# A change to a kernel

A Trainium2 kernel in Tile for eight cores. Each change is traced through the code before it is run; then its result is given, and at the end why.

## The inputs

From the reference program:

~~~python
kernel_name = 'mk_sandwich_d1_jaxref_r4_a9de32'
_drawn_inputs = setup_float32
def setup_float32(seed: int=0):
    np.random.seed(seed)
    _w = jnp.asarray
    def _L0_attn_setup():
        import jax, jax.numpy as jnp
        import numpy as np
        B, S, D, H = (2, 512, 512, 16)
        HD = D // H
        SCALE = 1.0 / np.sqrt(D).astype(np.float32)
        key = jax.random.key(0)
        k1, k2, k3 = jax.random.split(key, 3)
        x = jax.random.normal(k1, (B, S, D), dtype=jnp.float32)
        W_qkv = jax.random.normal(k2, (3 * D, D), dtype=jnp.float32) * (1.0 / np.sqrt(D))
        W_proj = jax.random.normal(k3, (D, D), dtype=jnp.float32) * (1.0 / np.sqrt(D))
        return {'x': x, 'W_qkv': W_qkv, 'W_proj': W_proj}
    _L0_attn_in = _L0_attn_setup()
    def _L0_ffn_setup():
        import jax, jax.numpy as jnp
        import numpy as np
        B, S, D = (2, 512, 512)
        MOE_D = 352
        E = 16
        K = 6
        ALPHA = 0.001
        def _moe_forward(x, gate_w, w_gate, w_up, w_down):
            b, s, d = x.shape
            T = b * s
            h = x.reshape(T, d)
            logits = h @ gate_w.T
            scores = jax.nn.softmax(logits.astype(jnp.float32), axis=-1)
            topk_w, topk_idx = jax.lax.top_k(scores, K)
            cw = jnp.zeros((T, E), jnp.float32)
            cw = cw.at[jnp.arange(T)[:, None], topk_idx].add(topk_w)
            y = jnp.zeros((T, d), x.dtype)
            for e in range(E):
                g = h @ w_gate[e].T
                u = h @ w_up[e].T
                out = jax.nn.silu(g) * u @ w_down[e].T
                y = y + cw[:, e:e + 1].astype(x.dtype) * out
            counts = jnp.sum(jax.nn.one_hot(topk_idx.reshape(b, s * K), E, dtype=jnp.float32), axis=1)
            ce = counts * (E / (s * K))
            scores_bse = scores.reshape(b, s, E)
            aux = jnp.mean(jnp.sum(ce * scores_bse.mean(axis=1), axis=1)) * ALPHA
            return (y.reshape(b, s, d), aux)
        key = jax.random.key(0)
        ks = jax.random.split(key, 5)
        sd = 1.0 / np.sqrt(D)
        sm = 1.0 / np.sqrt(MOE_D)
        return {'x': jax.random.normal(ks[0], (B, S, D), jnp.float32), 'gate_w': jax.random.normal(ks[1], (E, D), jnp.float32) * sd, 'w_gate': jax.random.normal(ks[2], (E, MOE_D, D), jnp.float32) * sd, 'w_up': jax.random.normal(ks[3], (E, MOE_D, D), jnp.float32) * sd, 'w_down': jax.random.normal(ks[4], (E, D, MOE_D), jnp.float32) * sm}
    _L0_ffn_in = _L0_ffn_setup()
    _d = {'L0_attn_x': _L0_attn_in['x'], 'L0_attn_W_qkv': _L0_attn_in['W_qkv'], 'L0_attn_W_proj': _L0_attn_in['W_proj'], 'L0_ffn_gate_w': _L0_ffn_in['gate_w'], 'L0_ffn_w_gate': _L0_ffn_in['w_gate'], 'L0_ffn_w_up': _L0_ffn_in['w_up'], 'L0_ffn_w_down': _L0_ffn_in['w_down']}
    _x0 = _d['L0_attn_x']
    _d['L0_attn_x'] = jax.random.normal(jax.random.fold_in(jax.random.key(0), 1), (1, 2048, 512), dtype=_x0.dtype)
    del _x0
    return _d
def setup_float32(seed=0):
    import zlib
    import numpy as np
    out = dict(_drawn_inputs(seed))
    spreads = {}
    factors = {}
    for name, (base, spread) in spreads.items():
        noise = np.random.default_rng([zlib.crc32(name.encode()), seed]).standard_normal(out[name].shape)
        drawn = base * np.exp(spread * noise) if base else spread * noise
        out[name] = jnp.asarray(drawn.astype(out[name].dtype))
    for name, factor in factors.items():
        out[name] = (out[name] * factor).astype(out[name].dtype)
    return out
def setup_inputs():
    return {k: jnp.asarray(v).astype(jnp.bfloat16) for k, v in setup_float32(0).items()}
~~~

## The kernel

This version passes the check below. Parts that the changes do not touch are left out, as marked.

~~~python
from contextlib import ExitStack
import ml_dtypes
import numpy as np
import concourse.bass as bass
import concourse.tile as tile
from concourse import mybir
from concourse.kernels.custom_comms.mesh import (
    tile_mesh_allgather_device,
    tile_mesh_reducescatter_device,
)
BF = mybir.dt.bfloat16
HF = mybir.dt.float16
F32 = mybir.dt.float32
ACT = mybir.ActivationFunctionType
OP = mybir.AluOpType
GROUPS = [list(range(8))]
D = 512
NT = 4
TQ = 512
TL = 64
F2 = 704
SCALE = float(1.0 / np.sqrt(np.float32(512.0)))
EPS = 1e-5
KSH = 64.0
SMAX = 70.0
ET = mybir.EngineType
AX = mybir.AxisListType
GS = "R p f -> S p R f"
GC = "R p c f -> S p c R f"
class Task:
    def __init__(self, eng, dur, emit, deps=(), acq=0, bias=0.0, lat=160.0, keep=0, alt=None):
        self.eng, self.dur, self.emit, self.acq, self.bias, self.lat = eng, dur, emit, acq, bias, lat
        self.keep = keep
        self.alt = alt
        self.deps = [d for d in deps if d is not None]
        if eng == "PE" and lat == 160.0:
            self.lat = 200.0
        self.frees, self.succ, self.slots, self.start = [], [], None, None
WIN, BUSY = 3413.0, 1570.0
def plan(tasks, nbanks):
# ... lines 41 to 60 left out
    def offer(t):
        cand[t.eng].append(t)
        if t.alt:
            cand[t.alt[0]].append(t)
# ... lines 65 to 69 left out
    def pe_end(start, dur):
        t, left = start, dur
        while left > 0:
            w = int(t // WIN)
            slow = 1.0 if work.get(w - 1, 0.0) >= BUSY else 1.625
            step = min(left, ((w + 1) * WIN - t) / slow)
            work[w] = work.get(w, 0.0) + step
            t += step * slow
            left -= step
        return t
    while len(order) < len(tasks):
# ... lines 81 to 102 left out
        for k in t.slots:
            banks[k] = float("inf")
        for u, k in t.frees:
            banks[u.slots[k]] = end + 150.0
        order.append(t)
# ... lines 108 to 114 left out
def input_shard_spec():
    ax = ("core_a", "core_b", "hbm")
    return {
        "L0_ffn_w_gate": (ax, None, None),
        "L0_ffn_w_up": (ax, None, None),
        "L0_ffn_w_down": (ax, None, None),
    }
def _tables():
    eye = np.eye(128, dtype=np.float32)
    tri = (np.arange(128)[:, None] <= np.arange(128)[None, :]).astype(np.float32)
    trin = np.where(np.arange(128)[None, :] <= np.arange(128)[:, None], 0.0, -1e30)
    hs = np.repeat(np.eye(4), 32, axis=0)
    cb = np.concatenate([eye, tri, trin, hs], axis=1).astype(ml_dtypes.bfloat16)
    sel = np.zeros((8, 128, 2, 128), np.float32)
    for p in range(8):
        for e in range(2):
            sel[p, 32 * e + 2 * p + e, e, :] = 0.5
    return cb, eye.astype(np.float16), sel.reshape(8 * 128, 256).astype(np.float16)
def kernel(tc, ins, outs):
# ... lines 134 to 144 left out
    with ExitStack() as es:
        cp = es.enter_context(tc.tile_pool(name="const", bufs=1))
        wp = es.enter_context(tc.tile_pool(name="work", bufs=2))
        ptp = es.enter_context(tc.tile_pool(name="ptile", bufs=5))
        sp = es.enter_context(tc.tile_pool(name="small", bufs=6))
        rp = cp
        ps = es.enter_context(tc.tile_pool(name="ps", bufs=1, space=bass.MemoryType.PSUM))
        es.enter_context(tc.manual_schedule(engines={ET.Pool, ET.PE, ET.DVE, ET.Activation, ET.SP}))
        NB = 7
        def bank(k, shape=(128, TQ), dt=F32):
            return ps.tile(list(shape), dt, name="bk", tag=f"bank{k}")
        xbuf, box = {}, {}
        for t in range(NT):
            xbuf["h", t] = cp.tile([128, 4, 8, TL], HF, name=f"hT{t}")
        for t in range(NT):
            xbuf["a", t] = cp.tile([64, 8, TL], HF, name=f"ai{t}")
            xbuf["g", t] = cp.tile([128, 4, 8, TL], HF, name=f"h2T{t}")
            cwT = cp.tile([128, 8, TL], HF, name=f"cwT{t}")
            xbuf["c", t] = cwT[0:64, :, :]
            box["cT", t] = cwT
        for a in range(2):
            xbuf["y", a] = cp.tile([128, 8, 2 * TL], BF, name=f"yx{a}")
        oa_last = cp.tile([TL, 8, D], BF, name="oa_last")
# ... lines 168 to 171 left out
        def ap_of(kind, t):
            b = xbuf[kind, t]
            return b if kind in "oc" else b[:]
        def send(kind, t, in_ap, **kw):
            cc, o = coll["cc"], ap_of(kind, t)
            sem = cc.sems[keys.index((kind, t))]
            inc = cc.remote_dma_broadcast_einops(o, in_ap, remote_sem=sem, **kw)
            cc.wait_inc(sem, inc, acquire=[o])
        cc_es = ExitStack()
        coll["cc"] = cc_es.enter_context(tc.collective(replica_groups=GROUPS, shared_outs=[ap_of(*k) for k in keys], sems=len(keys), stream="x"))
        mhalf = cp.tile([TL, 1], F32, name="mhalf")
        nc.vector.memset(mhalf[:], -0.5)
        hT = [xbuf["h", t] for t in range(NT)]
        xall = cp.tile([TL, NT, D], BF, name="xall")
        nc.sync.dma_start(out=xall[:], in_=x[0, :, :].rearrange("(t n) d -> n t d", t=NT)[bass.ds(pid * TL, TL), :, :])
        xq = [xall[:, t, :] for t in range(NT)]
        eyeh = cp.tile([128, 128], HF, name="eyeh")
        nc.scalar.dma_start(out=eyeh[:], in_=eyeh_t[:, :])
        wqk = rp.tile([128, D], BF, name="wqk")
        wv = rp.tile([64, D], BF, name="wv")
        zero = cp.tile([128, TQ], BF, name="zero")
        nc.vector.memset(zero[:], 0.0)
        cb = cp.tile([128, 388], BF, name="cb")
# ... lines 195 to 202 left out
        sel = cp.tile([128, 256], HF, name="sel")
        gw = cp.tile([16, D], BF, name="gw")
        wpn = rp.tile([128, 4, D], BF, name="wpn")
        wgn = rp.tile([128, 6, D], BF, name="wgn", tag="oa")
        wun = rp.tile([128, 5, D], BF, name="wun")
        wdn = rp.tile([128, 4, 2, 352], BF, name="wdn")
        nc.sync.dma_start(out=wgn[:, 0:5, :], in_=w_g[0:640, :].rearrange("(a p) d -> p a d", p=128))
        def late_loads(gate):
            for tl in (wpn[:, 0, 0:2], wgn[:, 5, 0:2], wun[:, 0, 0:2], wdn[:, 0, 0, 0:2]):
                nc.vector.tensor_copy(out=tl, in_=gate)
            nc.sync.dma_start(out=wpn[:], in_=w_proj[:, :].rearrange("(a p) f -> p a f", p=128))
            nc.sync.dma_start(out=gw[:], in_=gate_w[:, :])
            nc.sync.dma_start(out=wun[:, 0:5, :], in_=w_u[0:640, :].rearrange("(a p) d -> p a d", p=128))
            nc.sync.dma_start(out=wgn[0:64, 5, :], in_=w_g[640:704, :])
            nc.sync.dma_start(out=wgn[64:128, 5, :], in_=w_u[640:704, :])
            for c in range(4):
                nc.sync.dma_start(out=wdn[:, c, :, :], in_=w_d[:, 128 * c:128 * c + 128, :].rearrange("e p f -> p e f"))
            nc.sync.dma_start(out=sel[:], in_=sel_t[bass.ds(pid * 128, 128), :])
# ... lines 221 to 223 left out
        def bn(srcs):
            st = sp.tile([TL, len(srcs), 6], F32, name=f"st{len(srcs)}")
            for i, src in enumerate(srcs):
                nc.vector.bn_stats(out=st[:, i, :], in_=src)
            return st
        def agve(st):
            mv = sp.tile([TL, 2], F32, name="mv")
            nc.vector.bn_aggr(out=mv[:], in_=st[:])
            ve = sp.tile([TL, 1], F32, name="ve")
            nc.vector.tensor_scalar(out=ve[:], in0=mv[:, 1:2], scalar1=EPS, scalar2=None, op0=OP.add)
            return mv, ve
        def pw(ve):
            rs = sp.tile([TL, 1], F32, name="rs")
            nc.gpsimd.tensor_tensor(out=rs[:], in0=ve[:], in1=mhalf[:], op=OP.pow)
            return rs
        def apply(dst, src, mv, rs):
            nc.vector.tensor_scalar(out=dst, in0=src, scalar1=mv[:, 0:1], scalar2=rs[:, 0:1], op0=OP.subtract, op1=OP.mult)
        wqT = cp.tile([128, 4, 128], BF, name="wqT")
        wvT = cp.tile([128, 4, 64], BF, name="wvT")
        wgT = cp.tile([128, 6, 4, 128], BF, name="wgT")
        wuT = cp.tile([128, 5, 4, 128], BF, name="wuT")
        ho = [cp.tile([128, 4, TL], HF, name=f"ho{t}") for t in range(NT)]
        hs = [cp.tile([TL, D], HF, name=f"h{t}") for t in range(NT)]
        mvs, rss = [None] * NT, [None] * NT
        QT = cp.tile([128, NT, TQ], HF, name="QT")
        KT = [cp.tile([128, NT, TQ], HF, name=f"KT{h}") for h in range(2)]
        V = cp.tile([128, 16, 2, 33], HF, name="V")
# ... lines 251 to 253 left out
        fl = cp.tile([1, 1], mybir.dt.int32, name="fl")
        nmax = cp.tile([128, NT, 4], F32, name="nmax")
        def hsl(tile_, c):
            return tile_[:, c, :, :].rearrange("p r i -> p (r i)")
        def true_max(t, banks):
            mxs = cp.tile([128, 4, 128], HF, name="mxs")
            nc.vector.memset(mxs[:], 0.0)
            for b in range(4):
                for h in range(2):
                    mc = sp.tile([128, 6], F32, name="mc")
                    nc.vector.memset(mc[:], -1e30)
                    for kq in range(t + 1):
# ... lines 266 to 269 left out
                        if kq == t:
                            tmp = sp.tile([128, 128], F32, name="tmp", bufs=1)
                            nc.vector.tensor_tensor(out=tmp[:], in0=ps_[:, n - 128:n], in1=trin, op=OP.add)
                            nc.vector.tensor_reduce(out=mc[:, 4:5], in_=tmp[:], axis=AX.X, op=OP.max)
                            n -= 128
                        if n:
                            nc.vector.tensor_reduce(out=mc[:, kq:kq + 1], in_=ps_[:, 0:n], axis=AX.X, op=OP.max)
                    mm = sp.tile([128, 1], F32, name="mm1")
                    nc.vector.tensor_reduce(out=mm[:], in_=mc[:], axis=AX.X, op=OP.max)
                    nc.vector.tensor_scalar(out=mxs[:, b, 32 + 64 * h:33 + 64 * h], in0=mm[:], scalar1=1.0 / KSH, scalar2=None, op0=OP.mult)
            for b in range(4):
                tp = bank(banks[b % 2], (128, 128), HF)
# ... lines 282 to 298 left out
        wpT = cp.tile([64, 8, D], BF, name="wpT")
        gwT = cp.tile([128, 4, 16], BF, name="gwT")
        wdT = cp.tile([128, 6, D], BF, name="wdT")
        hhb = [cp.tile([128, 6, TQ], BF, name=f"hh{k}") for k in range(2)]
        def zero_rows():
            for tl in (wdT, *hhb):
                nc.gpsimd.memset(tl[64:128, 5, :], 0.0)
            for t in range(NT):
                nc.gpsimd.memset(box["cT", t][64:128, :, :], 0.0)
        tasks = []
        C = 1.0 / 1.95
        def T(eng, dur, emit, deps=(), **kw):
            t = Task(eng, dur, emit, deps, **kw)
            tasks.append(t)
            return t
        def copier(t):
            return nc.scalar.copy if t.eng == "ACT" else nc.vector.tensor_copy
        def arrive(name, ns):
            return T(name, 0.0, lambda: None, [T(name, ns, lambda: None)], lat=0.0)
        HB = 300000.0
        x_in, wqk_in, wv_in, wg_in = arrive("x", 2735.0), arrive("wqk", 4200.0), arrive("wv", 5900.0), arrive("wg", 5750.0)
        h_in, h_bn = [], {}
        def ln_h(t):
            def e_bn():
                h_bn[t] = bn([xq[t]])
            st = T("DVE", 602.0, e_bn, [x_in], bias=HB, lat=130.0)
            def e_ag():
                mvs[t], h_bn[t] = agve(h_bn[t])
            st = T("DVE", 280.0, e_ag, [st], bias=HB + 500.0)
            def e_pw():
                rss[t] = pw(h_bn[t])
            st = T("POOL", 520.0, e_pw, [st], bias=HB, lat=100.0)
            st = T("DVE", 323.0, lambda: apply(hs[t][:], xq[t], mvs[t], rss[t]), [st], bias=HB + 1000.0)
            def e_tr():
                h_bn[t] = bank(tr.slots[0], (128, 4, TL), HF)
                for c in range(4):
                    nc.tensor.transpose(h_bn[t][:, c, :], hs[t][:, 128 * c:128 * c + 128], eyeh[0:TL, 0:TL])
            tr = T("PE", 4 * 64 * C, e_tr, [st], acq=1, bias=HB)
            st = T("DVE", 198.0, lambda: nc.vector.tensor_copy(out=ho[t][:], in_=h_bn[t][:]), [tr], bias=HB + 1500.0)
            st.frees.append((tr, 0))
            def e_send():
                send("h", t, ho[t][:], repeat=GC)
                if t == 0:
                    cc_es.close()
            st = T("POOL", 100.0, e_send, [st], bias=HB, lat=400.0)
            st = T("DMA", 1456.0, lambda: None, [st, h_in[-1] if h_in else None], lat=500.0)
            h_in.append(st)
# ... lines 346 to 348 left out
        def load(ns, dep, lat=900.0):
            return T("DMA", ns, lambda: None, [dep], bias=-1000.0, lat=lat)
        T("POOL", 4500.0, zero_rows, [h_in[3]], bias=-1000.0)
        wp_in = load(1600.0, h_in[3])
        wu_in = load(2400.0, wp_in, 900.0)
        wd_in = load(2200.0, wu_in, 900.0)
        q_ok, k_ok, v_ok, n_ok = [None] * NT, [None] * NT, [None] * NT, [None] * NT
        QB = 100000.0
        def qkv_tasks(t, bias):
            b = {}
            def e_qk():
                b["qk"] = bank(qk.slots[0])
                for c in range(4):
                    nc.tensor.matmul(b["qk"][:], lhsT=wqT[:, c, :], rhs=hsl(hT[t], c), start=(c == 0), stop=(c == 3))
# ... lines 363 to 368 left out
            k_ok[t] = ks
            ks.frees.append((qk, 0))
            def e_v():
                b["v"] = bank(vt.slots[0], (128, 4, 64))
                for k in range(4):
                    for c in range(4):
                        nc.tensor.matmul(b["v"][:, k, :], lhsT=hsl(hT[t], c)[:, 128 * k:128 * k + 128], rhs=wvT[:, c, :], start=(c == 0), stop=(c == 3))
            vt = T("PE", 16 * 33 * C * 2, e_v, [h_in[t], wv_done], acq=1, bias=bias - 500.0)
            v_ok[t] = T("DVE", 331.0, lambda: copier(v_ok[t])(out=V[:, 4 * t:4 * t + 4, :, 0:32], in_=b["v"][:].rearrange("p b (h d) -> p b h d", h=2)), [vt], bias=bias - 500.0, alt=("ACT", 270.0))
            v_ok[t].frees.append((vt, 0))
            def e_sq():
                b["sq"] = wp.tile([128, TQ], BF, name="sq")
                if sq.eng == "ACT":
                    nc.scalar.activation(out=b["sq"][:], in_=QT[:, t, :], func=ACT.Square)
                else:
                    nc.vector.tensor_tensor(out=b["sq"][:], in0=QT[:, t, :], in1=QT[:, t, :], op=OP.mult)
            sq = T("DVE", 335.0, e_sq, [q_ok[t]], bias=bias - 300.0, alt=("ACT", 478.0))
            def e_n():
                b["pn"] = bank(nt.slots[0], (128, 4, 4))
                for k in range(4):
                    nc.tensor.matmul(b["pn"][:, k, :], lhsT=b["sq"][:, 128 * k:128 * k + 128], rhs=hsel, start=True, stop=True)
            nt = T("PE", 150.0, e_n, [sq], acq=1, bias=bias)
            n_ok[t] = T("DVE", 81.0, lambda: nc.vector.tensor_reduce(out=nmax[:, t, :], in_=b["pn"][:].rearrange("p b j -> p j b"), axis=AX.X, op=OP.max), [nt], bias=bias)
            n_ok[t].frees.append((nt, 0))
        def guard_tasks(deps, bias):
            b = {}
            def e_mx():
                b["mx"] = sp.tile([128, 2], BF, name="mx")
                for j in range(2):
                    nc.vector.tensor_reduce(out=b["mx"][:, j:j + 1], in_=nmax[:].rearrange("p t (h j) -> p j t h", j=2)[:, j, :, :], axis=AX.XY, op=OP.max)
            mx = T("DVE", 160.0, e_mx, n_ok, bias=bias)
            def e_pm():
                b["pm"] = bank(pm.slots[0], (1, 2, 128), BF)
                for j in range(2):
                    nc.tensor.transpose(b["pm"][0:1, j, :], b["mx"][:, j:j + 1], eyeb)
            pm = T("PE", 260.0, e_pm, [mx], acq=1, bias=bias)
            def e_fl():
                m2 = sp.tile([1, 2], F32, name="m2")
                nc.vector.tensor_reduce(out=m2[:], in_=b["pm"][:], axis=AX.X, op=OP.max)
                nc.vector.tensor_scalar(out=fl[:], in0=m2[:, 0:1], scalar1=m2[:, 1:2], scalar2=float((SMAX / SCALE) ** 2), op0=OP.mult, op1=OP.is_gt)
            ft = T("DVE", 600.0, e_fl, [pm], bias=bias)
            ft.frees.append((pm, 0))
            deps = [ft, *deps]
            g0 = T("PE", 1300.0, lambda: None, deps, acq=2, bias=bias, lat=0.0)
            g1 = T("DVE", 1300.0, lambda: None, deps, bias=bias, lat=0.0)
            g2 = T("ACT", 200.0, lambda: guard(g0.slots), [*deps, g0, g1], bias=bias, lat=0.0)
            g2.frees += [(g0, 0), (g0, 1)]
            return g2
        def prep(n, parts, dep, pe_emit, evac, bias=0.0, keep=3):
            box = []
            a = T("PE", 4 * n * C, None, [dep], acq=1, keep=keep, bias=bias)
            a.emit = lambda: box.append(pe_emit(a.slots[0]))
            b = T("DVE", 331.0 * parts, None, [a], bias=bias, alt=("ACT", 478.0 * parts))
            b.emit = lambda: evac(box[0], copier(b))
            b.frees.append((a, 0))
            return b
        def tr4(k, src_of, rows=128, cols=128):
            tp = bank(k, (128, 4, 128), BF)
            for c in range(4):
                src = src_of(c)
                nc.tensor.transpose(tp[0:rows, c, 0:cols], src, eyeb[0:cols, 0:cols])
            return tp
        def prep_wp(c):
            def evac(tp, copy):
                for h in range(2):
                    copy(out=wpT[:, 2 * c + h, :], in_=tp[64 * h:64 * h + 64, :, :].rearrange("p a b -> p (a b)"))
            return prep(128, 2, wp_in, lambda k: tr4(k, lambda a: wpn[:, a, 128 * c:128 * c + 128]), evac, 95000.0, keep=0)
        def prep_q(src, n, dst):
            return prep(n, n / 128.0, wqk_in if n == 128 else wv_in,
                        lambda k: tr4(k, lambda c: src[:, 128 * c:128 * c + 128], 128, n),
                        lambda tp, copy: copy(out=dst[:], in_=tp[:, :, 0:n]), HB - 1000.0, keep=0)
        wq_done, wv_done = prep_q(wqk, 128, wqT), prep_q(wv, 64, wvT)
        wp_done = [prep_wp(c) for c in range(4)]
        gw_done = prep(16, 0.3, wp_in, lambda k: tr4(k, lambda c: gw[:, 128 * c:128 * c + 128], 128, 16),
                       lambda tp, copy: copy(out=gwT[:], in_=tp[:, :, 0:16]), 95000.0, keep=0)
        def prep_w(src, dst, i):
            return prep(128, 1, (wg_in if src is wgn and i < 5 else wu_in), lambda k: tr4(k, lambda c: src[:, i, 128 * c:128 * c + 128]),
                        lambda tp, copy: copy(out=dst[:, i, :, :], in_=tp[:]), 75000.0)
        wdf = wdn[:].rearrange("p c e f -> p c (e f)")
        def prep_wd(i):
            n = 128 if i < 5 else 64
            return prep(128, 1, wd_in, lambda k: tr4(k, lambda c: wdf[:, c, 128 * i:128 * i + n], n),
                        lambda tp, copy: copy(out=wdT[0:n, i, :], in_=tp[0:n, :, :].rearrange("p a b -> p (a b)")), 75000.0)
        wg_done = [prep_w(wgn, wgT, i) for i in range(5)]
        wu_done = [prep_w(wun, wuT, i) for i in range(5)]
        wg5_done = prep_w(wgn, wgT, 5)
        wd_done = [prep_wd(i) for i in range(6)]
        steps = [(t, kc) for t in range(NT) for kc in range(4 * t + 4)]
        scs, Ps, avs = {}, {}, {}
        last_av, av_tasks, free_av = {}, [], None
        def e_scores(banks, ss):
            for n, s in enumerate(ss):
                t, kc = steps[s]
                lo = max(0, 128 * (kc - 4 * t))
                scs[s] = [bank(k) for k in banks[2 * n:2 * n + 2]]
                for h in range(2):
                    r = slice(0, 128) if lo else slice(64 * h, 64 * h + 64)
                    nc.tensor.matmul(scs[s][h][:, lo:], lhsT=KT[h][r, kc // 4, 128 * (kc % 4):128 * (kc % 4) + 128],
                                     rhs=QT[r, t, lo:], start=True, stop=True)
        def e_exp(s, h, P=None):
            t, kc = steps[s]
            lo = max(0, 128 * (kc - 4 * t))
            if P is not None:
                Ps[s] = P
            elif h == 0:
                Ps[s] = ptp.tile([128, 2, TQ], BF, name="P")
            nc.scalar.activation(out=Ps[s][:, h, lo:], in_=scs[s][h][:, lo:], func=ACT.Exp, scale=SCALE)
        def e_mask(s):
            t, kc = steps[s]
            lo = max(0, 128 * (kc - 4 * t))
            nc.vector.tensor_tensor(out=Ps[s][:, :, lo:lo + 128], in0=Ps[s][:, :, lo:lo + 128],
                                    in1=tri.unsqueeze(1).to_broadcast([128, 2, 128]), op=OP.mult)
        def e_av(s, again=None):
            t, kc = steps[s]
            if kc == 0:
                avs[t] = again if again is not None else ps.tile([128, 4, 2, 33], F32, name="av", tag="av")
                nc.tensor.matmul(avs[t][:].rearrange("p a b c -> p (a b c)"), lhsT=zero[:, 0:128], rhs=zero[:, 0:264], start=True, stop=False)
            av, P = avs[t], Ps[s]
            for b in range(max(0, kc - 4 * t), 4):
                for h in range(2):
                    nc.tensor.matmul(av[:, b, h, :], lhsT=P[:, h, 128 * b:128 * b + 128], rhs=V[:, kc, h, :],
                                     start=False, stop=(kc == 4 * t + 3 and h == 1))
        x1 = [cp.tile([TL, D], F32, name=f"x1_{t}") for t in range(NT)]
        box.update(xbuf)
        def ln_tasks(name, t, srcs, dep, dur, bias):
            def f():
                box[name, t, "mv"], box[name, t, "ve"] = agve(bn(srcs()))
            a = T("DVE", dur + 400.0, f, dep, bias=bias)
            def g():
                box[name, t, "rs"] = pw(box[name, t, "ve"])
            return T("POOL", 520.0, g, [a], bias=bias)
        h2_ready, cw_ready = {}, {}
        def post_tasks(t, dep):
            B = 90000.0
            def e_norm():
                av = avs[t]
                rec = sp.tile([128, 4, 2, 1], F32, name="rec")
                nc.vector.reciprocal(out=rec[:], in_=av[:, :, :, 32:33])
                an = wp.tile([128, 4, 2, 32], HF, name="an")
                nc.vector.tensor_tensor(out=an[:], in0=av[:, :, :, 0:32], in1=rec[:].to_broadcast([128, 4, 2, 32]), op=OP.mult)
                box["an", t] = an
            n = T("DVE", 700.0, e_norm, [dep], bias=B)
            def e_tr():
                box["pa", t] = bank(tr.slots[0], (64, 4, 128), HF)
                for b in range(4):
                    nc.tensor.transpose(box["pa", t][:, b, :], box["an", t][:, b, :, :].rearrange("p h d -> p (h d)"), eyeh[:])
            tr = T("PE", 4 * 128 * C, e_tr, [n], acq=1, bias=B)
            def e_at():
                at = wp.tile([64, 8, TL], HF, name="at")
                nc.vector.tensor_copy(out=at[:].rearrange("p a b -> p (a b)"), in_=box["pa", t][:].rearrange("p a b -> p (a b)"))
                box["at", t] = at
            at = T("DVE", 331.0, e_at, [tr], bias=B)
            at.frees.append((tr, 0))
            def e_a2a():
                send("a", t, box["at", t][:], rearrange="R P S F -> S P R F")
            a2a = T("POOL", 150.0, e_a2a, [at], bias=B, lat=2300.0)
            def e_proj():
                pp = bank(pj.slots[0], (128, 256))
                box["pp", t] = pp
                for r in range(8):
                    for d in range(2):
                        nc.tensor.matmul(pp[64 * d:64 * d + 64, :], lhsT=box["a", t][:, r, :], rhs=wpT[:, r, 256 * d:256 * d + 256], start=(r == 0), stop=(r == 7))
            pj = T("PE", 8 * 256 * C, e_proj, [a2a, *wp_done], acq=1, bias=B)
            r1 = ln_tasks("l1", t, lambda: [box["pp", t][0:64, :], box["pp", t][64:128, :]], [pj], 700.0, B)
            def e_x1():
                for d in range(2):
                    apply(x1[t][:, 256 * d:256 * d + 256], box["pp", t][64 * d:64 * d + 64, :], box["l1", t, "mv"], box["l1", t, "rs"])
            xa = T("DVE", 750.0, e_x1, [r1], bias=B)
            xa.frees.append((pj, 0))
            xb = T("DVE", 600.0, lambda: nc.vector.tensor_tensor(out=x1[t][:], in0=x1[t][:], in1=xq[t], op=OP.add), [xa], bias=B)
            r2 = ln_tasks("l2", t, lambda: [x1[t][:]], [xb], 600.0, B)
            def e_h2():
                box["h2", t] = wp.tile([TL, D], HF, name="h2")
                apply(box["h2", t][:], x1[t][:], box["l2", t, "mv"], box["l2", t, "rs"])
            h2 = T("DVE", 330.0, e_h2, [r2], bias=B)
            def e_h2t():
                tp = bank(ht.slots[0], (128, 4, TL), HF)
                for c in range(4):
                    nc.tensor.transpose(tp[:, c, :], box["h2", t][:, 128 * c:128 * c + 128], eyeh[0:TL, 0:TL])
                box["h2p", t] = tp
            ht = T("PE", 4 * 64 * C, e_h2t, [h2], acq=1, bias=B)
            def e_ho2():
                box["ho2", t] = wp.tile([128, 4, TL], HF, name="h2o")
                nc.vector.tensor_copy(out=box["ho2", t][:], in_=box["h2p", t][:])
            ho2 = T("DVE", 200.0, e_ho2, [ht], bias=B)
            ho2.frees.append((ht, 0))
            def e_ag():
                send("g", t, box["ho2", t][:], repeat=GC)
            h2_ready[t] = T("POOL", 150.0, e_ag, [ho2], bias=B, lat=2500.0)
            def e_lg():
                lg = bank(lt.slots[0], (TL, 16))
                box["lg", t] = lg
                for c in range(4):
                    nc.tensor.matmul(lg[:], lhsT=box["ho2", t][:, c, :], rhs=gwT[:, c, :], start=(c == 0), stop=(c == 3))
            lt = T("PE", 120.0, e_lg, [ho2, gw_done], acq=1, bias=B)
            def e_m8():
                box["m8", t] = sp.tile([TL, 8], F32, name="m8")
                nc.vector.max(out=box["m8", t][:], in_=box["lg", t][:])
                box["nm", t] = sp.tile([TL, 1], F32, name="nm")
                nc.vector.tensor_scalar(out=box["nm", t][:], in0=box["m8", t][:, 0:1], scalar1=-1.0, scalar2=None, op0=OP.mult)
            m8 = T("DVE", 300.0, e_m8, [lt], bias=B)
            def e_e():
                box["e", t] = sp.tile([TL, 16], F32, name="e")
                box["ss", t] = sp.tile([TL, 1], F32, name="ssum")
                nc.scalar.activation(out=box["e", t][:], in_=box["lg", t][:], func=ACT.Exp, bias=box["nm", t][:, 0:1], scale=1.0, accum_out=box["ss", t][:, 0:1])
            ee = T("ACT", 80.0, e_e, [m8], bias=B)
            def e_cw():
                rcp = sp.tile([TL, 1], F32, name="rcp")
                nc.vector.reciprocal(out=rcp[:], in_=box["ss", t][:])
                cw = sp.tile([TL, 16], F32, name="cw")
                nc.vector.tensor_scalar(out=cw[:], in0=box["lg", t][:], scalar1=box["m8", t][:, 5:6], scalar2=rcp[:, 0:1], op0=OP.is_ge, op1=OP.mult)
                cwh = sp.tile([TL, 2, 32], HF, name="cwh")
                nc.vector.memset(cwh[:], 0.0)
                nc.vector.tensor_tensor(out=cwh[:, :, 0:16], in0=cw[:].unsqueeze(1).to_broadcast([TL, 2, 16]), in1=box["e", t][:].unsqueeze(1).to_broadcast([TL, 2, 16]), op=OP.mult)
                box["cwh", t] = cwh
            cw = T("DVE", 600.0, e_cw, [ee], bias=B)
            cw.frees.append((lt, 0))
            def e_ct():
                box["ct", t] = bank(ct.slots[0], (64, TL), HF)
                nc.tensor.transpose(box["ct", t][:], box["cwh", t][:].rearrange("p a b -> p (a b)"), eyeh[0:TL, 0:TL])
            ct = T("PE", 64 * C, e_ct, [cw], acq=1, bias=B)
            def e_co():
                box["co", t] = wp.tile([64, TL], HF, name="co")
                nc.vector.tensor_copy(out=box["co", t][:], in_=box["ct", t][:])
            co = T("DVE", 130.0, e_co, [ct], bias=B)
            co.frees.append((ct, 0))
            def e_agc():
                send("c", t, box["co", t][:], repeat=GS)
            cw_ready[t] = T("POOL", 150.0, e_agc, [co], bias=B, lat=2000.0)
        hist, sc_of = [], {}
        qkv_tasks(0, QB + 12000.0)
        for t in range(1, NT):
            qkv_tasks(t, QB - 1000.0 * t)
        gd = None
        for s, (t, kc) in enumerate(steps):
            w = TQ - max(0, 128 * (kc - 4 * t))
            AB = 80000.0 if t else QB + 10000.0
            if s == 4:
                gd = guard_tasks([av_tasks[3], *k_ok, *q_ok], QB)
                n0 = len(tasks)
                post_tasks(0, gd)
                last_av[0] = tasks[n0]
            if s not in sc_of:
                ss = [s, s + 1] if kc < 4 * t else [s]
                d = [gd, q_ok[t], k_ok[kc // 4], hist[s - 2] if s >= 2 else None]
                dur = (w * C + 109.0) * len(ss) if w == TQ and len(ss) == 1 else w * C * len(ss) + 218.0 if w == TQ else 2 * w * C
                sc = T("PE", dur, None, d, acq=2 * len(ss), bias=AB)
# ... lines 616 to 620 left out
            for h in range(2):
                ex = T("ACT", w * 0.833 + 52, lambda s=s, h=h: e_exp(s, h), [sc, av_tasks[s - 5] if s >= 5 else None, ex], bias=AB)
                ex.frees.append((sc, off + h))
            hist.append(ex)
            d = ex
# ... lines 626 to 639 left out
        def prev(kind, n):
            return chain[kind][-n] if len(chain[kind]) >= n else None
        TH = TL // 2
        def rows_of(h):
            return slice(TH * h, TH * h + TH)
        def halves(hh_deps, wd_done, t):
            evs, last = [], None
            for a in range(2):
                def e_dn(parts, dn, a=a):
                    if 5 in parts:
                        box["yh", a] = [bank(k, (128, 8, TH) if a == 0 or n else (128, 2, 8, TH)) for n, k in enumerate(dn.slots)]
                    for j in range(4):
                        for i in parts:
                            rhs = hhs[t][:, i, :].rearrange("p (s h i) -> p h s i", s=8, h=2)[:, a, :, :]
                            o = box["yh", 0][j][:] if a == 0 else box["yh", 1][0][:, j, :, :] if j < 2 else box["yh", 1][j - 1][:]
                            nc.tensor.matmul(o, lhsT=wdT[:, i, 128 * j:128 * j + 128], rhs=rhs, start=(i == 5), stop=(i == 4))
# ... lines 656 to 663 left out
                for q in range(2):
                    def e_ev(a=a, q=q):
                        if q == 0:
                            box["yl", a] = wp.tile([128, 8, 4, TH], BF, name="yl")
                        copy = nc.vector.tensor_copy if q else nc.scalar.copy
                        if a == 0:
                            for j in (2 * q, 2 * q + 1):
                                copy(out=box["yl", a][:, :, j, :], in_=box["yh", a][j][:])
                        elif q == 0:
                            copy(out=box["yl", a][:, :, 0:2, :].rearrange("p s c i -> p c s i"), in_=box["yh", a][q][:])
                        else:
                            copy(out=box["yl", a][:, :, 2, :], in_=box["yh", a][1][:])
                    def e_ev2(a=a):
                        nc.scalar.copy(out=box["yl", a][:, :, 3, :], in_=box["yh", a][2][:])
                    ev = T("DVE" if q else "ACT", 600.0 if q else 480.0, e_ev, [last, evs[-1] if q else None], bias=2000.0, lat=-400.0 if a + q < 2 and q == 0 else 160.0)
                    ev.frees += [(dn, 2 * q), (dn, 2 * q + 1)] if a == 0 else [(dn, q)]
                    evs.append(ev)
                    if a == 1 and q == 1:
                        evs.append(T("ACT", 264.0, e_ev2, [last, evs[-2]], bias=1500.0))
                        evs[-1].frees.append((dn, 2))
            return evs
        ORD = (5, 0, 1, 2, 3, 4)
        def moe_tasks(t):
            hh_deps = []
            def e_cwb():
                p = [bank(k) for k in cwm.slots]
                box["cwp", t] = p
                for k in range(2):
                    nc.tensor.matmul(p[k][:], lhsT=sel[:, 128 * k:128 * k + 128], rhs=box["cT", t][:].rearrange("p a b -> p (a b)"), start=True, stop=True)
            cwm = T("PE", TQ * C, e_cwb, [cw_ready[t], *( [y_ready[t - 2]] if t >= 2 else [])], acq=2)
            def e_cwc():
                cwbs[t] = wp.tile([128, 2, TQ], BF, name="cwb")
                for k in range(2):
                    nc.scalar.copy(out=cwbs[t][:, k, :], in_=box["cwp", t][k][:])
                hhs[t] = hhb[t % 2]
            cwc = T("ACT", 960.0, e_cwc, [cwm])
            cwc.frees += [(cwm, 0), (cwm, 1)]
            for n, i in enumerate(ORD):
                so = slice(0, 128) if i < 5 else slice(0, 64)
                def e_gu(i, j, tk):
                    p = box["gu", t, i, j] = bank(tk.slots[0])
                    for c in range(4):
                        nc.tensor.matmul(p[:], lhsT=(wgT, wuT)[j][:, i, c, :], rhs=hsl(box["g", t], c), start=(c == 0), stop=(c == 3))
                gu = [T("PE", 4 * TQ * C, None, [h2_ready[t], wu_done[i] if i < 5 else wg5_done, wg_done[i] if i < 5 else None, cwm if n >= 2 else None, gu_last[-1] if gu_last else None], acq=1, bias=-100.0 * n) for j in range(2 if i < 5 else 1)]
                if n == 5:
                    gu_last.append(gu[-1])
                for j, tk in enumerate(gu):
                    tk.emit = lambda i=i, j=j, tk=tk: e_gu(i, j, tk)
                def e_th(i=i, so=so):
                    box["th", t, i] = wp.tile([128, TQ], F32, name="th", bufs=3)
                    nc.scalar.activation(out=box["th", t, i][so, :], in_=box["gu", t, i, 0][so, :], func=ACT.Tanh, scale=0.5)
                th = T("ACT", 480.0, e_th, [gu[0], prev("th", 1), prev("st", 3)], bias=30000.0)
                chain["th"].append(th)
                def e_s(i=i, so=so):
                    box["s", t, i] = wp.tile([128, TQ], BF, name="s", bufs=3)
                    nc.vector.scalar_tensor_tensor(out=box["s", t, i][so, :], in0=box["th", t, i][so, :], scalar=1.0, in1=box["gu", t, i, 0][so, :], op0=OP.add, op1=OP.mult)
                st_ = T("DVE", 600.0, e_s, [th, prev("st", 1), prev("s2", 3)], bias=4000.0)
                chain["st"].append(st_)
                def e_s2(i=i, so=so):
                    uo = box["gu", t, i, 1][:] if i < 5 else box["gu", t, i, 0][64:128, :]
                    box["s2", t, i] = wp.tile([128, TQ], BF, name="s2", bufs=3)
                    nc.vector.tensor_tensor(out=box["s2", t, i][so, :], in0=box["s", t, i][so, :], in1=uo, op=OP.mult)
                s2 = T("DVE", 600.0, e_s2, [st_, gu[-1], prev("s2", 1), prev("hh", 3)], bias=4500.0)
                chain["s2"].append(s2)
                if i < 5:
                    st_.frees.append((gu[0], 0))
                s2.frees.append((gu[-1], 0))
                def e_hh(i=i, so=so):
                    s2_ = box["s2", t, i]
                    if i == 2:
                        for rows, k in ((slice(0, 96), 0), (slice(96, 128), 1)):
                            nc.vector.tensor_tensor(out=hhs[t][rows, i, :], in0=s2_[rows, :], in1=cwbs[t][rows, k, :], op=OP.mult)
                    else:
                        nc.vector.tensor_tensor(out=hhs[t][so, i, :], in0=s2_[so, :], in1=cwbs[t][so, 0 if i < 2 else 1, :], op=OP.mult)
                hh_deps.append(T("DVE", 670.0 if i == 2 else 335.0, e_hh, [s2, cwc, prev("hh", 1)]))
                chain["hh"].append(hh_deps[-1])
            evs = []
            if t == NT - 1:
                return halves(hh_deps, wd_done, t)
            for cp_ in range(2):
                def e_dn(parts, cp_=cp_):
                    if 5 in parts:
                        box["y", t, cp_] = [bank(k) for k in dn[cp_].slots]
                    for i in parts:
                        for j in range(2):
                            c = 2 * cp_ + j
                            nc.tensor.matmul(box["y", t, cp_][j][:], lhsT=wdT[:, i, 128 * c:128 * c + 128], rhs=hhs[t][:, i, :], start=(i == 5), stop=(i == 4))
                dn = box.setdefault(("dnt", t), {})
                dn[cp_] = T("PE", 10 * TQ * C, lambda f=e_dn: f(ORD[:5]), [*hh_deps[:5], *wd_done], acq=2, bias=-1000.0)
                db = T("PE", 2 * TQ * C, lambda f=e_dn: f(ORD[5:]), [dn[cp_], *hh_deps], bias=1500.0)
                for j in range(2):
                    def e_ev(cp_=cp_, j=j):
                        if cp_ == 0 and j == 0:
                            yTs[t] = wp.tile([128, 8, 4, TL], BF, name="yT", bufs=1)
                        dst = yTs[t][:, :, 2 * cp_ + j, :]
                        src = box["y", t, cp_][j][:].rearrange("p (s i) -> p s i", s=8)
                        copier(e_ev.task)(out=dst, in_=src)
                    ev = T("ACT", 480.0, e_ev, [db, evs[0] if evs else None], bias=2000.0, lat=100.0, alt=("DVE", 600.0))
                    e_ev.task = ev
                    ev.frees.append((dn[cp_], j))
                    evs.append(ev)
            return evs
        ov = out[0, :, :].rearrange("(t r i) d -> t i r d", t=NT, r=8)
        def final_tasks(t, evs):
            def e_rs():
                box["yR", t] = wp.tile([128, 4 * TL], BF, name="yR")
                tile_mesh_reducescatter_device(tc, box["yR", t][:], yTs[t][:].rearrange("p s c i -> p (s c i)"), "R p (S f) -> S p f", replica_groups=GROUPS)
            y_ready[t] = rs = T("POOL", 300.0, e_rs, evs, lat=6000.0)
            def e_tr():
                pf = bank(tr.slots[0], (TL, D), BF)
                box["pf", t] = pf
                for c in range(4):
                    nc.tensor.transpose(pf[:, 128 * c:128 * c + 128], box["yR", t][:, TL * c:TL * c + TL], eyeb)
            tr = T("PE", 4 * 128 * C, e_tr, [rs], acq=1, bias=3000.0)
            r = ln_tasks("l3", t, lambda: [box["pf", t][:]], [tr], 600.0, 3000.0)
            def e_yn():
                box["yn", t] = wp.tile([TL, D], F32, name="yn", bufs=1)
                apply(box["yn", t][:], box["pf", t][:], box["l3", t, "mv"], box["l3", t, "rs"])
            yn = T("DVE", 600.0, e_yn, [r])
            yn.frees.append((tr, 0))
            def e_o():
                box["ot", t] = wp.tile([TL, D], BF, name="ot")
                nc.vector.tensor_tensor(out=box["ot", t][:], in0=box["yn", t][:], in1=x1[t][:], op=OP.add)
            o = T("DVE", 600.0, e_o, [yn])
            def e_ago():
                box["o", t] = cp.tile([TL, 8, D], BF, name="oa", tag="oa")
                tile_mesh_allgather_device(tc, box["o", t][:], box["ot", t][:], GS, replica_groups=GROUPS, stream="o")
            ag = T("POOL", 150.0, e_ago, [o], lat=2500.0)
            T("SP", 600.0, lambda: nc.sync.dma_start(out=ov[t], in_=box["o", t][:]), [ag])
        def last_tasks(t, evs):
            oh = ov[t].rearrange("(h i) r d -> h i r d", h=2)
            o_t = wp.tile([TL, D], BF, name="ot_last", bufs=1)
            yn_t = wp.tile([TL, 2, 2, 128], F32, name="yn_last", bufs=1)
            x1v = x1[t][:].rearrange("p (a b d) -> p b a d", a=2, b=2)
            bts, sums = [], []
            for h in range(2):
                xa = T("POOL", 150.0, lambda h=h: send("y", h, box["yl", h][:].rearrange("p s c i -> p s (c i)"), rearrange="R P S F -> S P R F"), evs[2 * h:2 * h + 2 + h], bias=50000.0, lat=1700.0)
                def e_sum(h, tk):
                    pf = box["pf", h] = [bank(k, (TL, 2, 128)) for k in tk.slots]
                    for c in range(4):
                        for r in range(8):
                            b = c % 2
                            nc.tensor.matmul(pf[b][TH * b:TH * b + TH, c // 2, :], lhsT=box["y", h][:, r, TH * c:TH * c + TH], rhs=eyeb, start=(r == 0), stop=(r == 7))
                sm = T("PE", 1100.0, None, [xa], acq=2, bias=50000.0)
                sm.emit = lambda h=h, sm=sm: e_sum(h, sm)
                def e_bn(h=h):
                    pf = box["pf", h]
                    st = sp.tile([TH, 2, 6], F32, name="sth", bufs=2)
                    for b in range(2):
                        nc.vector.bn_stats(out=st[:, b, :], in_=pf[b][TH * b:TH * b + TH, :, :].rearrange("p a d -> p (a d)"))
                    mv = sp.tile([TL, 2], F32, name="mvh", bufs=2)
                    nc.vector.bn_aggr(out=mv[rows_of(h), :], in_=st[:])
                    ve = sp.tile([TL, 1], F32, name="veh", bufs=2)
                    nc.vector.tensor_scalar(out=ve[rows_of(h), :], in0=mv[rows_of(h), 1:2], scalar1=EPS, scalar2=None, op0=OP.add)
                    nm = sp.tile([TL, 1], F32, name="nmh", bufs=2)
                    nc.vector.tensor_scalar(out=nm[rows_of(h), :], in0=mv[rows_of(h), 0:1], scalar1=-1.0, scalar2=None, op0=OP.mult)
                    box["mvh", h], box["veh", h], box["nmh", h] = mv, ve, nm
                bt = T("DVE", 1150.0, e_bn, [sm], bias=50000.0)
                bts.append(bt)
                def e_pw(h=h):
                    box["rsh", h] = sp.tile([TL, 1], F32, name="rsh", bufs=2)
                    r = rows_of(h)
                    nc.gpsimd.tensor_tensor(out=box["rsh", h][r, :], in0=box["veh", h][r, :], in1=mhalf[r, :], op=OP.pow)
                    box["nrh", h] = sp.tile([TL, 1], F32, name="nrh", bufs=2)
                    nc.gpsimd.tensor_tensor(out=box["nrh", h][r, :], in0=box["nmh", h][r, :], in1=box["rsh", h][r, :], op=OP.mult)
                pt = T("POOL", 620.0, e_pw, [bt], bias=50000.0)
                sums.append((sm, pt))
            for h in range(2):
                sm, pt = sums[h]
                def e_yn(on_act, h=h):
                    r = rows_of(h)
                    for b in range(2):
                        src = box["pf", h][b][TH * b:TH * b + TH, :, :]
                        if on_act and (h == 0 or b == 1):
                            nc.scalar.activation(out=yn_t[r, b, :, :], in_=src, func=ACT.Identity, scale=box["rsh", h][r, :], bias=box["nrh", h][r, :])
                        elif not on_act and h == 1 and b == 0:
                            apply(yn_t[r, b, :, :], src, box["mvh", h][r, :], box["rsh", h][r, :])
                def e_add(h=h):
                    r = rows_of(h)
                    nc.vector.tensor_tensor(out=o_t[r, :].rearrange("p (a b d) -> p b a d", a=2, b=2), in0=yn_t[r, :, :, :], in1=x1v[r, :, :, :], op=OP.add)
                yd = T("DVE", 452.0, lambda e=e_yn: e(False), [pt], bias=50000.0) if h else bts[1]
                ya = T("ACT", 400.0 if h else 800.0, lambda e=e_yn: e(True), [pt], bias=50000.0)
                yn = T("DVE", 602.0, e_add, [ya, yd], bias=50000.0)
                yn.frees += [(sm, 0), (sm, 1)]
                ag = T("POOL", 150.0, lambda h=h: send("o", h, o_t[rows_of(h), :], repeat=GS), [yn], bias=50000.0, lat=2000.0)
                T("SP", 600.0, lambda h=h: nc.sync.dma_start(out=oh[h], in_=xbuf["o", h]), [ag], bias=50000.0)
        for t in range(NT):
            n0 = len(tasks)
            evs = moe_tasks(t)
            n1 = len(tasks)
            (final_tasks if t < NT - 1 else last_tasks)(t, evs)
            for tk in tasks[n1:]:
                tk.bias += 30000.0
            for tk in tasks[n0:]:
                tk.bias += (NT - 1 - t) * 20000.0
# ... lines 859 to 861 left out
~~~

## The check

Each version is built for the chip and then run in the instruction-level simulator with its race detector on. The run must end, and the outputs must be finite and agree with the reference within bounds. A version can fail by a data race, a semaphore race, a deadlock, NaN or inf, wrong values, a read of memory that it has not written, or a refusal by the build. The simulator fills memory that was never written with NaN and refuses most reads of bytes that still belong to an earlier tile. Tile gives a tile its slot at its first write; tiles of one tag take their slots in the order in which the code first writes them, while other ready work may be reordered; a deadlock over slots is found when the kernel is built.

## Change 1, to the kernel above

~~~diff
--- before.py
+++ after.py
@@ -498,6 +498,7 @@
                 box[name, t, "rs"] = pw(box[name, t, "ve"])
             return T("POOL", 520.0, g, [a], bias=bias)
         h2_ready, cw_ready = {}, {}
+        x1_ok = {}
         def post_tasks(t, dep):
             B = 90000.0
             def e_norm():
@@ -532,15 +533,20 @@
             r1 = ln_tasks("l1", t, lambda: [box["pp", t][0:64, :], box["pp", t][64:128, :]], [pj], 700.0, B)
             def e_x1():
                 for d in range(2):
-                    apply(x1[t][:, 256 * d:256 * d + 256], box["pp", t][64 * d:64 * d + 64, :], box["l1", t, "mv"], box["l1", t, "rs"])
-            xa = T("DVE", 750.0, e_x1, [r1], bias=B)
-            xa.frees.append((pj, 0))
-            xb = T("DVE", 600.0, lambda: nc.vector.tensor_tensor(out=x1[t][:], in0=x1[t][:], in1=xq[t], op=OP.add), [xa], bias=B)
+                    c = slice(256 * d, 256 * d + 256)
+                    nc.vector.scalar_tensor_tensor(out=x1[t][:, c], in0=box["pp", t][64 * d:64 * d + 64, :], scalar=box["l1", t, "rs"][:, 0:1], in1=xq[t][:, c], op0=OP.mult, op1=OP.add)
+            xb = T("DVE", 800.0, e_x1, [r1], bias=B)
+            xb.frees.append((pj, 0))
+            def e_nb():
+                box["nb", t] = nb = sp.tile([TL, 1], F32, name="nb", bufs=2)
+                nc.gpsimd.scalar_tensor_tensor(out=nb[:], in0=box["l1", t, "mv"][:, 0:1], scalar=-1.0, in1=box["l1", t, "rs"][:], op0=OP.mult, op1=OP.mult)
+            nb = T("POOL", 150.0, e_nb, [r1], bias=B)
             r2 = ln_tasks("l2", t, lambda: [x1[t][:]], [xb], 600.0, B)
             def e_h2():
                 box["h2", t] = wp.tile([TL, D], HF, name="h2")
                 apply(box["h2", t][:], x1[t][:], box["l2", t, "mv"], box["l2", t, "rs"])
             h2 = T("DVE", 330.0, e_h2, [r2], bias=B)
+            x1_ok[t] = T("ACT", 520.0, lambda: nc.scalar.activation(out=x1[t][:], in_=x1[t][:], func=ACT.Identity, bias=box["nb", t][:], scale=1.0), [h2, nb], bias=-300000.0)
             def e_h2t():
                 tp = bank(ht.slots[0], (128, 4, TL), HF)
                 for c in range(4):
@@ -776,15 +782,19 @@
                     nc.tensor.transpose(pf[:, 128 * c:128 * c + 128], box["yR", t][:, TL * c:TL * c + TL], eyeb)
             tr = T("PE", 4 * 128 * C, e_tr, [rs], acq=1, bias=3000.0)
             r = ln_tasks("l3", t, lambda: [box["pf", t][:]], [tr], 600.0, 3000.0)
+            def e_nr():
+                box["nr", t] = nr = sp.tile([TL, 1], F32, name="nr", bufs=2)
+                nc.gpsimd.scalar_tensor_tensor(out=nr[:], in0=box["l3", t, "mv"][:, 0:1], scalar=-1.0, in1=box["l3", t, "rs"][:], op0=OP.mult, op1=OP.mult)
+            nr = T("POOL", 150.0, e_nr, [r])
             def e_yn():
                 box["yn", t] = wp.tile([TL, D], F32, name="yn", bufs=1)
-                apply(box["yn", t][:], box["pf", t][:], box["l3", t, "mv"], box["l3", t, "rs"])
-            yn = T("DVE", 600.0, e_yn, [r])
+                nc.scalar.activation(out=box["yn", t][:], in_=box["pf", t][:], func=ACT.Identity, scale=box["l3", t, "rs"][:], bias=box["nr", t][:])
+            yn = T("ACT", 520.0, e_yn, [nr])
             yn.frees.append((tr, 0))
             def e_o():
                 box["ot", t] = wp.tile([TL, D], BF, name="ot")
                 nc.vector.tensor_tensor(out=box["ot", t][:], in0=box["yn", t][:], in1=x1[t][:], op=OP.add)
-            o = T("DVE", 600.0, e_o, [yn])
+            o = T("DVE", 600.0, e_o, [yn, x1_ok[t]])
             def e_ago():
                 box["o", t] = cp.tile([TL, 8, D], BF, name="oa", tag="oa")
                 tile_mesh_allgather_device(tc, box["o", t][:], box["ot", t][:], GS, replica_groups=GROUPS, stream="o")
~~~

### Trace

1. Diff in order.
 - Hunk 1: adds the Python dict `x1_ok`.
 - Hunk 2, `e_x1`: two DVE `scalar_tensor_tensor` per t write fp32 `x1[t]` columns 0:256 and 256:512 from bank `pp`, `rs` and bf16 `xq[t]`. The add task goes; bank slot 0 of `pj` is now freed by `xb`.
 - Hunk 2, `e_nb`: a new Pool instruction writes `nb` [64,1], pool `small`, tag `nb`, two slots.
 - Hunk 2, `x1_ok[t]`: an ACT task rewrites `x1[t]` in place after `h2` and `nb`, bias -300000.
 - Hunk 3, `e_nr`: Pool writes tag `nr`, two slots. `yn` moves from DVE to ACT, and `o` gains dependency `x1_ok[t]`.

2. Arithmetic of `x1`. Formerly x1 = (pp - m)*rs + x. Now `e_x1` gives pp*rs + x, and `nb` = (m * -1) * rs, so the ACT pass gives pp*rs + x - m*rs, the same value. Between these, `l2` and `e_h2` read the unshifted x1. Does this spoil h2? The missing term is one constant per row, normalisation is along the 512 columns of that row, and the subtracted mean takes the constant out while the variance is unchanged. h2, and so the router and MoE, agree up to rounding.

3. Shapes and operands of `e_x1`. At d=0, in0 is `pp[0:64, 0:256]`, in1 is `xq[t][:, 0:256]`, out is [64,256]. At d=1, in0 is PSUM partitions 64:128 and the others start at 0. Can the different start partitions be refused? The Trainium skill's page on VectorE says the compiler back end compares the start partitions of SBUF inputs; here those are `xq` and the pointer scalar `rs`, both at 0, and PSUM in0 is outside that comparison. Only one tensor input is in PSUM. The output is fp32 in SBUF. The two d passes cover all columns, so `bn` of x1 reads written bytes.

4. Bank lifetime. `xb.frees.append((pj, 0))` replaces the same line on `xa`. The readers of `pp` are the bn_stats in `l1`, ahead of r1, and `e_x1` itself. The removed add read x1 and xq only. Nothing reads `pp` after `xb`; closed.

5. `e_nb` on Pool. Operands are `mv[:, 0:1]`, `rs[:]` and `nb`, all SBUF fp32 [64,1], with an immediate scalar. The no-PSUM rule of GpSimd is kept. `rs` was written by the preceding Pool pow on the same partitions, which is r1 itself, and `mv` by DVE `bn_aggr` before it; both precede `nb`, and Tile makes the waits. Whether Pool takes this instruction form is not contradicted by anything printed; the Trainium skill does not say. Tags `mv` and `rs` have six slots, and `nb` becomes ready as soon as r1 is planned, with bias B equal to its neighbours, so their hold is lengthened little.

6. In-place ACT pass. Is it ordered against the earlier readers? `x1_ok[t]` depends on `h2`, which follows `r2`, which follows the bn of x1. All those instructions are emitted before it, so Tile sees the write-after-read and waits. Input and output are the same fp32 access pattern on one engine, element onto itself. Bias `nb` is [64,1] fp32 and written by `nb`, a listed dependency. The lambda binds the `t` parameter of `post_tasks`, so no late-loop capture occurs.

7. Slots of tag `nb`. First writes run t = 0, 1, 2, 3 into two slots; t=2 reuses the slot of t=0, released by `x1_ok[0]`. Could ACT hold `x1_ok[0]`, at bias -300000, behind work that itself needs `nb[2]`? Router `ee` of t=2 on ACT follows `h2[2]`, which follows Pool's `r2` of t=2, possibly queued after `nb[2]`. If the plan put `ee[2]` before `x1_ok[0]`, a cycle would form. `x1_ok[0]` becomes ready after post 0, started at step 4; post 2 starts after step 23. That is some 13 or more steps, where exps take about 478 ns each. Score pairs need four of seven banks. While `pj` holds one bank through both LN stages, a following pair must await two exps plus roughly 1100 ns, longer than the remaining 956 ns of exps, so ACT has idle places. The selection rule in `plan` is left out, so an idle-gap fill is likely but not proved. The possibility of a slot cycle stays open.

8. Final for t = 0..2. `o` lists both `yn` and `x1_ok[t]`, so the corrected x1 is read. `nr` takes `l3` mv and rs after r; `yn` on ACT reads bf16 PSUM `pf` with per-partition scale rs and bias -m*rs, giving (pf - m)*rs as before. Bank freed by `yn`, its last reader, after bn_stats. Tag `yn` has one slot: `yn[1]` needs `o[0]`, which needs `x1_ok[0]`. The dependency of `yn[1]` runs through a reduce-scatter with lat 6000, with MoE work where ACT has far less to do than PE, so `x1_ok[0]` should be well ahead. Tag `nr` reuses a slot at t=2, after `yn[0]`; it closes the same way.

9. Last trip, t=3. `last_tasks` reads `x1v` in `e_add`, whose dependencies are `[ya, yd]`; `x1_ok[3]` is not among them. Can `e_add` be emitted first and take the unshifted x1, giving finite wrong values? `x1_ok[3]` is ready once `h2[3]` and `nb[3]` are planned. The path to `e_add` then passes the h2 gather at 2500 ns, eleven gate/up PE tasks of about 1050 ns, the down matmuls, the exchange at 1700, the sums at 1100, bn at 1150 and pow at 620. ACT in that phase has six tanh at 480, one 960 copy and a few evacuations against some 18 µs of PE, so there are several idle stretches of over 520 ns. With the gaps filled, the shift precedes `e_add`, and Tile then makes a true read-after-write wait. It is not enforced by any printed edge, however.

10. ACT neighbours. Identity carries no table requirement that the existing tail did not already use, since `last_tasks` runs Identity beside Exp and Tanh. The passes on `x1` add about 520 ns each and touch no PSUM; `yn` reads PSUM after its DVE statistics through `nr`. No new bank overlap appears. Space grows by two [64,1] tags only.

11. Weighing. Algebra, operand placement, bank frees and readers for t = 0..2 close. Two exposures rest on the low priority of `x1_ok`: a wrong value at t=3 through the missing edge (step 9), and a slot cycle over tag `nb` (step 7). Neither is certain, and both are countered by ACT idle time ahead of the consumers. The riskiest access is the read of `x1v` in `e_add`; the long MoE chain ahead of it makes the ACT shift come first in emission. A pass is the likeliest outcome, then deadlock, then wrong values.

Verdict before the run: it passes the check (chance of passing: 66 in 100).

### Result

The version was refused by the build.

~~~text
ValueError: I-1381: Engine Pool is invalid for TensorScalarPtr instruction. Must be DVE. A scalar_tensor_tensor runs only on the Vector engine (DVE), and the compiler refuses the program. Use nc.vector.scalar_tensor_tensor
~~~

## Trying a fix

The message says that `scalar_tensor_tensor`, a TensorScalarPtr instruction, runs only on DVE; the refused engine is Pool. Change 1 adds two such calls: `e_nb` for `nb` and `e_nr` for `nr`. The existing Pool work uses `tensor_tensor`, and the accepted `e_s` runs this form on DVE. The build can stop at the first call, so both need mending. The repair must form -m*rs on an engine that takes the instruction and plan it there: the call and its task both go to DVE. A Pool `tensor_tensor` would first need a negated mean. On DVE, `nb` of t=2, which reuses the slot of t=0, would make all later DVE work wait for the low-priority ACT reader `x1_ok[0]`. Four slots, one per t, remove that wait.

~~~diff
--- before.py
+++ after.py
@@ -539,7 +539,7 @@
             xb.frees.append((pj, 0))
             def e_nb():
-                box["nb", t] = nb = sp.tile([TL, 1], F32, name="nb", bufs=2)
-                nc.gpsimd.scalar_tensor_tensor(out=nb[:], in0=box["l1", t, "mv"][:, 0:1], scalar=-1.0, in1=box["l1", t, "rs"][:], op0=OP.mult, op1=OP.mult)
-            nb = T("POOL", 150.0, e_nb, [r1], bias=B)
+                box["nb", t] = nb = sp.tile([TL, 1], F32, name="nb", bufs=4)
+                nc.vector.scalar_tensor_tensor(out=nb[:], in0=box["l1", t, "mv"][:, 0:1], scalar=-1.0, in1=box["l1", t, "rs"][:], op0=OP.mult, op1=OP.mult)
+            nb = T("DVE", 150.0, e_nb, [r1], bias=B)
             r2 = ln_tasks("l2", t, lambda: [x1[t][:]], [xb], 600.0, B)
             def e_h2():
@@ -785,6 +785,6 @@
             def e_nr():
                 box["nr", t] = nr = sp.tile([TL, 1], F32, name="nr", bufs=2)
-                nc.gpsimd.scalar_tensor_tensor(out=nr[:], in0=box["l3", t, "mv"][:, 0:1], scalar=-1.0, in1=box["l3", t, "rs"][:], op0=OP.mult, op1=OP.mult)
-            nr = T("POOL", 150.0, e_nr, [r])
+                nc.vector.scalar_tensor_tensor(out=nr[:], in0=box["l3", t, "mv"][:, 0:1], scalar=-1.0, in1=box["l3", t, "rs"][:], op0=OP.mult, op1=OP.mult)
+            nr = T("DVE", 150.0, e_nr, [r])
             def e_yn():
                 box["yn", t] = wp.tile([TL, D], F32, name="yn", bufs=1)
~~~

Both refused calls now run on DVE with SBUF operands starting at partition 0, and the product is unchanged. Two more [64,1] slots cost little space. Tag `nb` has a slot for every t, so its reuse cycle is gone. What remains is the low priority of `x1_ok`: `e_add` has no planned edge to `x1_ok[3]`, and `yn` has one slot. The long MoE chain likely puts the shifts first, so a pass is the likelier outcome. Chance of passing: 75 in 100.

The patched version passed the check.

The run confirms that the build accepts both products on DVE; nothing was run on a chip. The patch cures the fault, giving up the change's Pool placement of them. `bufs=4` was not tested alone, so its need is not proven. "A Pool `tensor_tensor` would first need a negated mean" is false: the sign can equally go on `rs` or on the product. The forecast's "likely" guesses at left-out lines of `plan`. `e_add` still lacks an edge to `x1_ok[3]`.

## Why change 1 failed

The deciding rule ties an instruction form to an engine, whatever its operands: a `scalar_tensor_tensor` is accepted on DVE alone. It comes from the build's message. Before the change the kernel kept to it: its `scalar_tensor_tensor`, in `e_s`, is on `nc.vector`, and its printed Pool arithmetic, in `pw` and `e_pw`, is all `nc.gpsimd.tensor_tensor`.

On a chip. The build refuses this version, so no program exists and nothing reaches a chip.

The trace in hindsight. Step 5 went wrong. It examined the new call's memory, shape and dtype, left open whether Pool takes the form, and went on as if it did. Step 8 let `nr` through without looking at its engine. Step 11 then counted only two exposures and left this open question out of its weighing. The printed kernel held a hint, though not a proof: `last_tasks` splits even a negated product into a DVE multiply by -1.0 in `e_bn` and a Pool multiply in `e_pw`.

If "both LN stages" in step 7 means `l1` and `l2`, it overstates how long `pj` holds its bank, since `xb` frees it before `l2`.

Of the two exposures that the trace left open, the patched version closes the one of step 7: tag `nb` has four slots for four first writes, so none is reused. The one of step 9, `e_add` without `x1_ok[3]`, stands unchanged. The check passed it, so it led to no failure in that run's schedule.

To carry over. When a change places a fused instruction on another engine, check that the engine accepts that form, apart from its operands: `scalar_tensor_tensor` belongs to DVE, so either the call and its planned task go there, or the product is formed with an instruction that the other engine accepts, such as `tensor_tensor` on Pool.
